# A change to a kernel

A Trainium2 kernel in raw Bass. Each change is traced through the code before it is run; then its result is given, and at the end why.

## The inputs

From the reference program:

~~~python
kernel_name = 'mk_decoder_postln_d1_seqx_r8_c7bbd2'
~~~

The reference program's inputs, by name, type and shape:

~~~text
x: float32 [8, 256, 256]
ctx_2048: float32 [8, 64, 256]
itok_BxS_0_1023: int32 [8, 256]
L0_attn_W_Q: float32 [16, 256, 128]
L0_attn_b_Q: float32 [16, 128]
L0_attn_W_K: float32 [16, 256, 128]
L0_attn_b_K: float32 [16, 128]
L0_attn_W_V: float32 [16, 256, 128]
L0_attn_b_V: float32 [16, 128]
L0_attn_W_O: float32 [16, 128, 256]
L0_attn_b_O: float32 [256]
L0_xattn_W_kvc: float32 [256, 64]
L0_xattn_W_dq: float32 [256, 96]
L0_xattn_W_uq: float32 [96, 2048]
L0_xattn_W_qr: float32 [96, 1024]
L0_xattn_W_uk: float32 [64, 2048]
L0_xattn_W_kr: float32 [64, 64]
L0_xattn_W_uv: float32 [64, 2048]
L0_xattn_W_o: float32 [2048, 256]
L0_ffn_router_w: float32 [8, 256]
L0_ffn_w_gate: float32 [8, 256, 176]
L0_ffn_w_up: float32 [8, 256, 176]
L0_ffn_w_down: float32 [8, 176, 256]
L0_ffn_sw_gate: float32 [256, 704]
L0_ffn_sw_up: float32 [256, 704]
L0_ffn_sw_down: float32 [704, 256]
L0_ffn_shared_gate_w: float32 [256]
~~~

## The kernel

This version passes the check below. Parts that the changes do not touch are left out, as marked.

~~~python
from contextlib import ExitStack
import numpy as np
import concourse.bass as bass
from concourse import mybir
ALU = mybir.AluOpType
ACT = mybir.ActivationFunctionType
F32 = mybir.dt.float32
F32R = mybir.dt.float32r
BF16 = mybir.dt.bfloat16
I32 = mybir.dt.int32
AX_X = mybir.AxisListType.X
P = 128
B, T, D = 8, 256, 256
KC = D // P
TT = T // P
NT = B * TT
H, HD = 16, 128
PAIRS = H // 2
UNITS = 2 * B
# ... lines 20 to 25 stand in the diff
GT = 512
GROUPS = B * T // GT
GTT = GT // P
RING = 4
BIG = 1e30
XSCALE = float(1.0 / np.sqrt(HD + R).astype(np.float32))
EPS = 1e-5
NEG = -1e30
def build(nc, t, out):
    ctx = ExitStack()
    with ctx:
        def sb(name, shape, dt=F32, where=ctx):
            return where.enter_context(nc.sbuf_tensor(name, shape, dt))
        def sem(name):
            return ctx.enter_context(nc.semaphore(name))
        bank = [ctx.enter_context(nc.psum_tensor(f"bank{i}", [P, 512], F32)) for i in range(8)]
        y = sb("y", [P, NT, D])
        xh = sb("xh", [P, KC, B * T], F32R)
        xl = sb("xl", [P, KC, B * T], F32R)
        ident = sb("ident", [P, P])
        ln_stats = sb("ln_stats", [P, NT, 6])
        ln_mv = sb("ln_mv", [P, NT, 2])
        mv_tile = sb("mv_tile", [P, GTT, 2])
        ln_std = sb("ln_std", [P, NT])
# ... lines 50 to 55 stand in the diff
        wuvT = sb("wuvT", [P, H, KVC], where=p0)
        wox = sb("wox", [P, H, D], where=p0)
        ctxT = sb("ctxT", [P, KC, B * KT], where=p0)
        wkvc = sb("wkvc", [P, KC, 2 * KVC], where=p0)
        wkr = sb("wkr", [KVC, 2, 2 * R], where=p0)
        wdq = sb("wdq", [P, KC, QC], where=p0)
        seg_i = sb("seg_i", [P, NT], I32, where=p0)
        seg = sb("seg", [P, NT], where=p0)
# ... lines 64 to 133 left out
        pen2 = sb("pen2", [P, NT, KT], where=p2w)
        p2w.close()
        p3 = ExitStack()
        guraw = sb("guraw", [P, RING, 2, KC, P], where=p3)
        dnraw = sb("dnraw", [P, RING, D], where=p3)
        p3x = ExitStack()
        xs = sb("xs", [P, TT, H, KT], where=p3x)
        xpT = sb("xpT", [P, TT, PAIRS, P], where=p3x)
        VO = sb("VO", [P, PAIRS, D], where=p3x)
        p3x.close()
        guh = sb("guh", [P, CH, 2, KC, P], F32R, where=p3)
# ... lines 145 to 152 stand in the diff
        rcol = [sb(f"rcol{i}", [P, NT], where=p3) for i in range(2)]
        comb = sb("comb", [P, NT, GATES], where=p3)
        crest = [sb(f"crest{i}", [P, NT, GATES], where=p3) for i in range(2)]
# ... lines 156 to 166 stand in the diff
        gu_t = sb("gu_t", [P, 2, GT], where=p3loop)
        hf = sb("hf", [P, 2, GT], where=p3loop)
        hh_ = sb("hh_", [P, 2, GT], F32R, where=p3loop)
        hl_ = sb("hl_", [P, 2, GT], F32R, where=p3loop)
        p3loop.close()
        p3.close()
        bQK, bS = (bank[0], bank[1]), (bank[2], bank[3])
        bT, bZ, bVO = bank[4], (bank[5], bank[7]), bank[6]
        ln_bank = (bank[6], bank[7])
        A_BANKS, KP_BANKS = (0, 1, 3, 4), (2, 0, 5)
        VO_BANKS, ROT_BANKS, F_BANKS = (5, 6, 7, 0), (1, 3, 4, 5), (2, 6)
        ROTS = PAIRS // 2
# ... lines 179 to 222 left out
        xtl_done = sem("xtl_done")
# ... lines 224 to 234 left out
        pre_cp = sem("pre_cp")
        ml_done = sem("ml_done")
        kp_lo = sem("kp_lo")
        at_lo = sem("at_lo")
        kr_mm = sem("kr_mm")
# ... lines 240 to 254 stand in the diff
        r_exp = sem("r_exp")
        comb_mm = sem("comb_mm")
        comb_cp = sem("comb_cp")
        g_done = sem("g_done")
        u_done = sem("u_done")
        k_done = sem("k_done")
        silu_done = sem("silu_done")
        gut_done = sem("gut_done")
        hf_done = sem("hf_done")
# ... lines 264 to 316 left out
        def ln_dve_normalise(dve, n, lo=0, hi=NT):
            if lo == 0:
                dve.wait_ge(std_done, n + 1)
                dve.reciprocal(ln_rstd[:, :], ln_std[:, :]).then_inc(rstd_done, 1)
                dve.wait_ge(rstd_done, n + 1)
            for i in range(lo, hi):
                dve.tensor_scalar(y[:, i, :], y[:, i, :], ln_mv[:, i, 0:1], ln_rstd[:, i:i + 1], ALU.subtract,
                                  ALU.mult).then_inc(xn_done, 1)
        def ln_dve_lo(dve, n, lo=0, hi=B):
            for g in range(lo, hi):
                dve.wait_ge(xth_done, B * n + g + 1)
                cols = slice(g * T, (g + 1) * T)
                dve.tensor_tensor(xl[:, :, cols], ln_bank[g % 2][:, :], xh[:, :, cols].bitcast(F32),
                                  ALU.subtract).then_inc(xtl_done, 1)
        def ln_pe_transpose(pe, n, lo=0, hi=B):
            for g in range(lo, hi):
                if g >= 2:
                    pe.wait_ge(xtl_done, B * n + g - 1)
                for i in range(TT):
                    pe.wait_ge(xn_done, NT * n + g * TT + i + 1)
                    for c in range(KC):
                        ins = pe.transpose(ln_bank[g % 2][:, c * T + i * P:c * T + (i + 1) * P],
                                           y[:, g * TT + i, c * P:(c + 1) * P], ident[:, :])
                ins.then_inc(xt_done, 1)
# ... lines 341 to 343 left out
        def cross_prologue(norm, latent, key_space, rotary):
            norm(0)
            key_space(0)
            key_space(1)
            latent()
            norm(1)
            for g in range(2, B):
                key_space(2 * g - 2)
                key_space(2 * g - 1)
                norm(g)
                if g in (3, 5):
                    rotary(g // 2 - 1)
            key_space(H - 2)
            key_space(H - 1)
            rotary(2)
            rotary(3)
        def cross(eng, prologue, body):
            prologue()
            with eng.Fori(0, B - 1) as b:
# ... lines 363 to 368 stand in the diff
            eng.wait_ge(pt_cp, 2 * NT + 2)
        UP = 2
        def mlp(eng, step, end):
            for s in range(-UP, 0):
                step(0, 0, s, 0, CH)
            for s in range(CH):
                step(0, 0, s, 0, 2 * CH)
            end(0)
            with eng.Fori(1, GROUPS - 1) as g:
                for s in range(CH):
                    step(g * CH, g, s, 0, 2 * CH)
# ... lines 380 to 383 left out
        def rows(c):
            return P if c % CH < CH - 1 else LAST
        def reuse(eng, sem_, base, k):
            if isinstance(base, int) and base + k < 2 and k < CH:
                return
            eng.wait_ge(sem_, base + (k if k % CH == 0 else k - 1))
        block = ctx.enter_context(nc.Block())
        @block.sync
        def _(sp):
            for j in range(4):
                cols = slice(j * 2 * T, (j + 1) * 2 * T)
                sp.dma_start(xraw[:, :, cols], t["xT"][:, :, cols]).then_inc(x_in[j], 16)
                if j == 0:
                    sp.dma_start(qkraw[0][:, :, :], t["wqk"][0]).then_inc(qkraw_in[0], 16)
                    sp.dma_start(cosT[:, :, :], t["cos"]).then_inc(cst_in, 16)
                    sp.dma_start(sinT[:, :, :], t["sin"]).then_inc(cst_in, 16)
                    sp.dma_start(vraw[:, :, :], t["wv"][0]).then_inc(vraw_in, 16)
# ... lines 401 to 406 stand in the diff
                sp.wait_ge(wqk_ready, pair * 2 + 1)
                sp.dma_start(qkraw[0][:, :, :], t["wqk"][pair * 2 + 2]).then_inc(qkraw_in[0], 16)
                sp.wait_ge(wv_ready, pair + 1)
                sp.dma_start(vraw[:, :, :], t["wv"][pair + 1]).then_inc(vraw_in, 16)
                sp.wait_ge(wqk_ready, pair * 2 + 2)
                sp.dma_start(qkraw[1][:, :, :], t["wqk"][pair * 2 + 3]).then_inc(qkraw_in[1], 16)
                sp.wait_ge(wo_ready, pair + 1)
                sp.dma_start(oraw[:, :, :], t["wo"][pair + 1]).then_inc(oraw_in, 16)
            phase_one_over(sp)
            sp.dma_start(wqr[:, :, :], t["wqr"]).then_inc(wqr_in, 16)
            sp.wait_ge(wqrl_done, 1)
            sp.dma_start(xcosQ[:, :], t["xcosQ"]).then_inc(table_in, 16)
            sp.dma_start(xsinQ[:, :], t["xsinQ"]).then_inc(table_in, 16)
            sp.wait_ge(qr_ready, 1)
            sp.wait_ge(a_done, 1)
            sp.wait_ge(pen_step, 5)
            sp.wait_ge(kr_done, 1)
            for c in range(CH):
                if c >= RING:
                    sp.wait_ge(wg_ready, c - RING + 1)
                sp.dma_start(guraw[:, c % RING, :, :, :], t["wgu"][c]).then_inc(raw_in[c % RING], 16)
# ... lines 428 to 436 stand in the diff
            sp.wait_ge(out_done, 16 * GROUPS)
        @block.gpsimd
        def _(pool):
            splits = [0]
            def split(hi, lo, raw, raw_sem, raw_count, number, ready):
# ... lines 442 to 445 left out
                pool.tensor_tensor(lo, raw, hi.bitcast(F32), ALU.subtract).then_inc(ready, 1)
            def split_qk(hh, pair, number):
                split(wqkh[hh][:, :, :], wqkl[hh][:, :, :], qkraw[hh][:, :, :], qkraw_in[hh],
                      (pair + 1) * 16, number, wqk_ready)
            def split_v(pair, number):
                split(wvh[:, :, :], wvl[:, :, :], vraw[:, :, :], vraw_in, (pair + 1) * 16, number, wv_ready)
# ... lines 452 to 457 stand in the diff
                    pool.wait_ge(ropemul_done, base + (k + 1))
                    if not (isinstance(base, int) and base + k < 2):
                        pool.wait_ge(s_done, base + (k - 1))
                    pool.tensor_tensor(qkr[:, k % 2, :, :], rcos[:, k % 2, :, :], rsin[:, k % 2, :, :],
                                       ALU.add).then_inc(rope_done, 1)
# ... lines 463 to 496 left out
            pool.tensor_tensor(pen[:, :, :], every_key, every_seg, ALU.subtract).then_inc(pen_step, 1)
            pool.wait_ge(kr_mul, 2)
            pool.tensor_tensor(krT[:, :, :], krc[:, :, :], krT[:, :, :], ALU.add).then_inc(kr_done, 1)
# ... lines 500 to 502 left out
            pool.tensor_scalar(pen[:, :, :], pen[:, :, :], float(-LOOKBACK), None, ALU.is_lt).then_inc(pen_step, 1)
            pool.wait_ge(pen_step, 3)
            pool.tensor_tensor(pen[:, :, :], pen[:, :, :], pen2[:, :, :], ALU.add).then_inc(pen_step, 1)
            pool.wait_ge(pen_step, 4)
            pool.tensor_scalar(pen[:, :, :], pen[:, :, :], NEG, None, ALU.mult).then_inc(pen_step, 1)
# ... lines 508 to 514 left out
            def subtract(b, j):
                pool.wait_ge(xmax_done, 2 * b + (j + 1))
                pool.tensor_tensor(xs[:, j, :, :], xs[:, j, :, :], xmax[:, j, :].unsqueeze(2).broadcast_to([P, H, KT]),
                                   ALU.subtract).then_inc(xsub_done, 1)
            def prologue():
                rotary(0)
                subtract(0, 0)
            def body(b, more):
                subtract(b, 1)
                if more:
                    rotary(b + 1)
# ... lines 526 to 541 stand in the diff
                pool.wait_ge(dnh_done, c + 1)
                pool.tensor_tensor(dnl[0:r, c, :], dnraw[0:r, c % RING, :], dnh[0:r, c, :].bitcast(F32),
                                   ALU.subtract).then_inc(wg_ready, 1)
        @block.scalar
        def _(act):
# ... lines 547 to 549 left out
            act.dma_start(ident[:, :], t["ident"]).then_inc(cst_in, 16)
            act.dma_start(bo[:, :], t["bo"]).then_inc(cst_in, 16)
            for b in range(B):
                act.wait_ge(x_in[b // 2], 16)
                cols = slice(b * T, (b + 1) * T)
                act.activation(xh[:, :, cols], xraw[:, :, cols], ACT.Copy).then_inc(xh_ready, 1)
# ... lines 556 to 558 left out
            act.activation(identb[:, :], ident[:, :], ACT.Copy).then_inc(consts, 1)
            act.activation(maskb[:, :], maskf[:, :], ACT.Copy).then_inc(consts, 1)
            def step(base, pair, s, lo, hi):
                early = isinstance(base, int) and base == 0
                k = s + QK
                if lo <= k < hi:
# ... lines 565 to 569 left out
                    for j in range(2):
                        col = (pair + ahead) * 4 + (2 * hh + j)
# ... lines 572 to 613 left out
            def key_space(h):
# ... lines 615 to 617 left out
            def latent(b):
                act.wait_ge(a_done, b + 1)
                act.activation(qch[:, :], bank[4][0:QC, 0:T], ACT.Copy).then_inc(qch_done, 1)
# ... lines 621 to 629 left out
            def rotary(b, lo, hi):
                for i in range(lo, hi):
# ... lines 632 to 634 left out
                    src = bank[ROT_BANKS[i]][:, :].rearrange("p (i t) -> p i t", i=2)
# ... lines 636 to 647 left out
            def weighted(b, lo, hi):
                for e in range(lo, hi):
                    act.wait_ge(vo_mm, 4 * b + (e + 1))
                    act.activation(VO[:, 2 * e:2 * e + 2, :], bank[VO_BANKS[e]][:, :], ACT.Copy).then_inc(vo_cp, 1)
            def transposed(b, j):
                for half in range(2):
                    act.wait_ge(e_done, 4 * b + (2 * j + half + 1))
# ... lines 655 to 669 left out
                transposed(b, 1)
                if more:
                    exp(b + 1, 0)
            cross(act, prologue, body)
# ... lines 674 to 703 stand in the diff
                act.wait_ge(mv_done, 2 * NT + g * GTT + GTT)
                act.sem_inc(passed_act, 1)
                cols = bass.ds(g * GTT, GTT)
                act.activation(ln_std[:, cols], ln_mv[:, cols, 1], ACT.Sqrt, bias=eps_t[:, 0:1]).then_inc(std_done, 1)
            def end(g):
                if isinstance(g, int) and g == GROUPS - 1:
# ... lines 710 to 712 left out
        def _(dve):
            for b in range(B):
                dve.wait_ge(xh_ready, b + 1)
                cols = slice(b * T, (b + 1) * T)
                dve.tensor_tensor(xl[:, :, cols], xraw[:, :, cols], xh[:, :, cols].bitcast(F32),
                                  ALU.subtract).then_inc(xl_ready, 1)
            dve.wait_ge(cst_in, 80)
            dve.sem_inc(yadd_done, 1)
            def step(base, pair, s, lo, hi):
                early = isinstance(base, int) and base == 0
                k = s + ROT
                if lo <= k < hi:
# ... lines 725 to 729 left out
                    dve.tensor_tensor(rsin[64:P, k % 2, :, :], qkb[0:64, k % 2, :, :], sinT[0:64, :, :],
                                      ALU.mult).then_inc(ropemul_done, 1)
# ... lines 732 to 760 left out
                if lo <= k < hi:
                    dve.wait_ge(exp_done, base + (k + 1))
                    dve.reciprocal(prec[:, k % 4, :], psums[:, k % 4, :]).then_inc(rec_done, 1)
                    dve.wait_ge(rec_done, base + (k + 1))
                    dve.tensor_scalar(prob[:, k % 4, 0:P], prob[:, k % 4, 0:P], prec[:, k % 4, 0:1], None, ALU.mult)
                    dve.tensor_scalar(prob[:, k % 4, P:3 * P], prob[:, k % 4, P:3 * P], prec[:, k % 4, 1:2],
                                      None, ALU.mult).then_inc(norm_done, 1)
                if s == -1:
                    dve.wait_ge(y_in, 16)
                    for i in range(NT):
                        dve.tensor_tensor(y[:, i, :], y[:, i, :], bo[:, :], ALU.add).then_inc(y_init, 1)
                    dve.wait_ge(y_init, NT)
# ... lines 773 to 777 left out
            for g in range(4):
                dve.wait_ge(pre_cp, g + 2)
                dve.tensor_tensor(AT[KVC:P, 4 * g:4 * g + 4, :], bank[A_BANKS[g]][0:KVC, 0:4 * QC],
                                  AT[0:KVC, 4 * g:4 * g + 4, :].bitcast(F32), ALU.subtract).then_inc(at_lo, 1)
            dve.wait_ge(pre_mm, 5)
            dve.tensor_tensor(kvcl[:, :], bank[2][:, :], kvch[:, :].bitcast(F32), ALU.subtract).then_inc(at_lo, 1)
            for j, (dst, table) in enumerate(((krc[:, :, :], xcosK), (krT[:, :, :], xsinK))):
                dve.wait_ge(kr_mm, j + 1)
                dve.tensor_tensor(dst, bank[(5, 7)[j]][:, :].rearrange("p (b k) -> p b k", b=B),
                                  table[:, :].unsqueeze(1).broadcast_to([P, B, KT]), ALU.mult).then_inc(kr_mul, 1)
            ln_dve_normalise(dve, 0, 0, 6)
            for g in range(4):
                dve.wait_ge(pre_cp, g + 6)
# ... lines 791 to 800 stand in the diff
                                  KPh[:, :, h, :].bitcast(F32), ALU.subtract).then_inc(kp_lo, 1)
            def latent(b):
                dve.wait_ge(qch_done, b + 1)
                dve.tensor_tensor(qcl[:, :], bank[4][0:QC, 0:T], qch[:, :].bitcast(F32), ALU.subtract).then_inc(qcl_done, 1)
            def rotary(b, lo, hi):
                for i in range(lo, hi):
                    dve.wait_ge(swap_cp, b * ROTS + (i + 1))
                    src = bank[ROT_BANKS[i]][:, :].rearrange("p (i t) -> p i t", i=2)
                    both = lambda table: table[:, :].unsqueeze(1).broadcast_to([P, 2, T])
                    dve.tensor_tensor(rq[:, i % 2, 0, :, :], src, both(xcosQ), ALU.mult)
                    dve.tensor_tensor(rq[:, i % 2, 1, :, :], rq[:, i % 2, 1, :, :], both(xsinQ), ALU.mult)\
# ... lines 812 to 817 left out
            def softmax_in(b, j):
                n = 2 * b + (j + 1)
                dve.wait_ge(c_done, n)
                for half in range(2):
                    dve.scalar_tensor_tensor(xs[:, j, 8 * half:8 * half + 8, :],
                                             bank[2 * j + half][:, :].rearrange("p (h k) -> p h k", h=8), XSCALE,
                                             pen[:, bass.ds(2 * b + j, 1), :].broadcast_to([P, 8, KT]),
                                             ALU.mult, ALU.add).then_inc(xs_done, 1)
            def maxima(b, j):
                dve.wait_ge(xs_done, 4 * b + (2 * j + 2))
                dve.tensor_reduce(xmax[:, j, :], xs[:, j, :, :], AX_X, ALU.max).then_inc(xmax_done, 1)
            def softmax_out(b, j):
                n = 2 * b + (j + 1)
                dve.wait_ge(xexp_done, n)
                dve.tensor_reduce(xsum[:, j, :], xs[:, j, :, :], AX_X, ALU.add).then_inc(xsum_done, 1)
                dve.wait_ge(xsum_done, n)
                dve.reciprocal(xrec[:, j, :], xsum[:, j, :]).then_inc(xrec_done, 1)
                dve.wait_ge(xrec_done, n)
                dve.tensor_tensor(xs[:, j, :, :], xs[:, j, :, :], xrec[:, j, :].unsqueeze(2).broadcast_to([P, H, KT]),
                                  ALU.mult).then_inc(xp_ready, 1)
            def add(b, j):
                dve.wait_ge(f_done, 2 * b + (j + 1))
                rows = y[:, bass.ds(2 * b + j, 1), :]
                dve.tensor_tensor(rows, bank[F_BANKS[j]][:, 0:D], rows, ALU.add).then_inc(y2_done, 1)
            def stats(b):
                for j in range(TT):
# ... lines 844 to 846 left out
                dve.wait_ge(stat_done, NT + 2 * b + 2)
                dve.sem_inc(passed_dve, 1)
                for j in range(TT):
                    ins = dve.bn_aggr(mv_tile[:, j, :], ln_stats[:, j, :])
                ins.then_inc(aggr_done, 1)
                dve.wait_ge(aggr_done, b + 1)
# ... lines 853 to 859 stand in the diff
                softmax_in(0, 0)
                maxima(0, 0)
            def body(b, more):
                softmax_in(b, 1)
                if more:
                    latent(b + 1)
# ... lines 866 to 873 left out
                add(b, 0)
                if more:
                    softmax_in(b + 1, 0)
                    maxima(b + 1, 0)
# ... lines 878 to 922 stand in the diff
                    b, r = k % CH % 2, rows(k)
                    dve.wait_ge(silu_done, base + (k + 1))
                    dve.wait_ge(u_done, base + (k + 1))
                    dve.tensor_tensor(gu_t[0:r, b, :], bank[2 + b][0:r, :], act_g[0:r, b, :], ALU.mult).then_inc(gut_done, 1)
                    dve.wait_ge(gut_done, base + (k + 1))
                    dve.wait_ge(k_done, base + (k + 1))
                    reuse(dve, hh_done, base, k)
                    dve.tensor_tensor(hf[0:r, b, :], bank[4 + b][0:r, :], gu_t[0:r, b, :], ALU.mult).then_inc(hf_done, 1)
                    dve.wait_ge(hh_done, base + (k + 1))
                    dve.tensor_tensor(hl_[0:r, b, :], hf[0:r, b, :], hh_[0:r, b, :].bitcast(F32),
# ... lines 933 to 938 stand in the diff
                dve.wait_ge(rstd_done, g + 3)
                for i in range(GTT):
                    rows_ = y[:, bass.ds(g * GTT + i, 1), :]
                    dve.tensor_scalar(rows_, rows_, ln_mv[:, bass.ds(g * GTT + i, 1), 0],
                                      ln_rstd[:, bass.ds(g * GTT + i, 1)], ALU.subtract, ALU.mult).then_inc(xn_done, 1)
            def end(g):
                dve.wait_ge(d_done, g * CH + CH)
                for j in range(2):
                    part = y[:, bass.ds(g * GTT + 2 * j, 2), :]
                    dve.tensor_tensor(part, bank[6 + j][:, :], part, ALU.add).then_inc(y3_done, 1)
                dve.wait_ge(y3_done, g * 2 + 2)
                dve.sem_inc(passed_dve, 1)
                for i in range(GTT):
                    dve.bn_stats(ln_stats[:, i, :], y[:, bass.ds(g * GTT + i, 1), :]).then_inc(stat_done, 1)
                dve.wait_ge(stat_done, 2 * NT + g * GTT + GTT)
# ... lines 954 to 958 left out
                dve.tensor_copy(ln_mv[:, bass.ds(g * GTT, GTT), :], mv_tile[:, :, :]).then_inc(mv_done, GTT)
# ... lines 960 to 963 left out
        def _(pe):
# ... lines 965 to 967 left out
            def three_pass(dst, lh, ll, rh, rl, first, last):
                pe.matmul(dst, lh, rh, start=first, stop=False)
                pe.matmul(dst, ll, rh, start=False, stop=False)
                return pe.matmul(dst, lh, rl, start=False, stop=last)
            def step(base, pair, s, lo, hi):
                early = isinstance(base, int) and base == 0
                k = s + SC
                if lo <= k < hi:
# ... lines 976 to 978 left out
                    dst, r = bS[k % 2], qkr[:, k % 2, :, :]
# ... lines 980 to 984 left out
                if lo <= k < hi:
# ... lines 986 to 992 left out
                    cols = slice(b * T, (b + 1) * T)
                    for j in range(2):
                        dst = bQK[k % 2][:, j * T:(j + 1) * T]
# ... lines 996 to 1000 left out
                    if hh == 0:
# ... lines 1002 to 1007 left out
                        for i in range(TT):
                            rows = slice(b * T + i * P, b * T + (i + 1) * P)
# ... lines 1010 to 1022 left out
                if lo <= k < hi:
# ... lines 1024 to 1029 left out
                    dst, w = bZ[k % 2][:, 0:T], slice(hh * HD, (hh + 1) * HD)
# ... lines 1031 to 1034 left out
                if lo <= k < hi and where(k)[1] == 1:
# ... lines 1036 to 1041 left out
                    for i in range(TT):
                        rows = slice(i * P, (i + 1) * P)
# ... lines 1044 to 1069 left out
            def key_space(h):
# ... lines 1071 to 1076 left out
                dst = bank[KP_BANKS[h % 3]][0:QC, :]
                pe.matmul(dst, AT[:, h, :], kvch[:, :], start=True, stop=False)
                pe.matmul(dst, AT[0:KVC, h, :], kvcl[0:KVC, :], start=False, stop=True).then_inc(pre_mm, 1)
            def latent(b):
                for c in range(KC):
                    ins = three_pass(bank[4][0:QC, 0:T], wdqh[:, c, :], wdql[:, c, :], xh[:, c, bass.ds(b * T, T)],
                                     xl[:, c, bass.ds(b * T, T)], c == 0, c == KC - 1)
                ins.then_inc(a_done, 1)
# ... lines 1085 to 1090 left out
            def scores(b, j):
                rows = slice(j * P, (j + 1) * P)
                for half in range(2):
# ... lines 1094 to 1097 left out
                    dst = bank[2 * j + half]
# ... lines 1099 to 1106 left out
            def transpose(b, j):
                pe.wait_ge(xp_ready, 2 * b + (j + 1))
                for half in range(2):
                    if j == 0:
                        pe.wait_ge(vo_cp, 4 * b + (2 + half))
                    else:
                        pe.wait_ge(pt_cp, 4 * b + (half + 3))
                    for i in range(4):
                        src = xs[:, j, 8 * half + 2 * i:8 * half + 2 * i + 2, :].rearrange("p h k -> p (h k)")
                        ins = pe.transpose(bank[6 + half][:, i * P:(i + 1) * P], src, ident[:, :])
                    ins.then_inc(e_done, 1)
# ... lines 1118 to 1134 left out
            def first_norm(g):
                if g == 1:
                    pe.wait_ge(kr_mul, 2)
                ln_pe_transpose(pe, 0, g, g + 1)
# ... lines 1139 to 1150 left out
            def prologue():
# ... lines 1152 to 1154 left out
                pe.wait_ge(xtl_done, B)
                scores(0, 0)
                scores(0, 1)
            def body(b, more):
# ... lines 1159 to 1173 left out
                transpose(b, 1)
                if more:
                    scores(b + 1, 0)
                output(b, 1)
                if more:
# ... lines 1179 to 1213 stand in the diff
                        for kc in range(KC):
# ... lines 1215 to 1222 stand in the diff
                        .then_inc(k_done, 1)
                k = s
                if lo <= k < hi:
                    b, r = k % 2, rows(k)
                    pe.wait_ge(hl_done, base + (k + 1))
                    if k == 0 and not (isinstance(g, int) and g == 0):
                        pe.wait_ge(y3_done, g * 2)
                    for i in range(GTT):
                        rs = slice(i * P, (i + 1) * P)
                        dst = bank[6 + i // 2][:, i % 2 * D:(i % 2 + 1) * D]
# ... lines 1233 to 1237 left out
def rope_tables():
    inv = (1.0 / np.float32(10000.0) ** (np.arange(0, HD, 2, dtype=np.float32) / HD)).astype(np.float32)
    ang = np.outer(np.arange(T, dtype=np.float32), inv).T
    scale = np.float32(HD ** -0.5)
# ... lines 1242 to 1245 left out
def layout(inp):
# ... lines 1247 to 1257 left out
    a["wo"] = n["L0_attn_W_O"].reshape(PAIRS, 2, HD, D).transpose(0, 2, 1, 3)
    a["bqk"] = np.stack([n["L0_attn_b_Q"][:, perm], n["L0_attn_b_K"][:, perm]], axis=1).reshape(2 * H, HD).T
    a["bv"] = n["L0_attn_b_V"].T
    a["bo"] = np.broadcast_to(n["L0_attn_b_O"], (P, D))
    a["cos"], a["sin"] = rope_tables()
    gate = np.concatenate([n["L0_ffn_w_gate"].transpose(1, 0, 2).reshape(D, E * I), n["L0_ffn_sw_gate"]], axis=1)
    up = np.concatenate([n["L0_ffn_w_up"].transpose(1, 0, 2).reshape(D, E * I), n["L0_ffn_sw_up"]], axis=1)
    down = np.concatenate([n["L0_ffn_w_down"].reshape(E * I, D), n["L0_ffn_sw_down"]], axis=0)
    pad = CH * P - (E * I + SI)
    gu = np.pad(np.stack([gate, up]), ((0, 0), (0, 0), (0, pad)))
# ... lines 1268 to 1274 stand in the diff
    swap = np.concatenate([np.arange(R // 2, R), np.arange(0, R // 2)])
    twice = lambda w, axis=-1: np.concatenate([w, w], axis=axis)
    a["wukT"] = n["L0_xattn_W_uk"].reshape(KVC, H, HD).transpose(2, 1, 0)
    a["wuqT"] = n["L0_xattn_W_uq"].reshape(QC, H, HD).transpose(2, 1, 0)
    a["wuvT"] = n["L0_xattn_W_uv"].reshape(KVC, H, HD).transpose(2, 1, 0)
    a["wox"] = n["L0_xattn_W_o"].reshape(H, HD, D).transpose(1, 0, 2)
    a["ctxT"] = n["ctx_2048"].reshape(B * KT, KC, P).transpose(2, 1, 0)
    a["wkvc"] = twice(n["L0_xattn_W_kvc"].reshape(KC, P, KVC).transpose(1, 0, 2))
    wkr = n["L0_xattn_W_kr"]
    halves = np.concatenate([np.arange(R // 2), np.arange(R // 2), np.arange(R // 2, R), np.arange(R // 2, R)])
# ... lines 1285 to 1290 left out
    for name, count in (("K", KT), ("Q", T)):
        half = R // 2
        inv = (1.0 / np.float32(10000.0) ** (np.arange(half, dtype=np.float32) / half)).astype(np.float32)
# ... lines 1294 to 1306 left out
def kernel(**inputs):
    import concourse.bacc as bacc
    from concourse.bass_utils import run_bass_kernel_spmd
    arrays = layout(inputs)
# ... lines 1311 to 1314 left out
~~~

## The check

Each version is built for the chip and then run in the instruction-level simulator with its race detector on. The run must end, and the outputs must be finite and agree with the reference within bounds. A version can fail by a data race, a semaphore race, a deadlock, NaN or inf, wrong values, a read of memory that it has not written, or a refusal by the build. The simulator fills memory that was never written with NaN and refuses most reads of bytes that still belong to an earlier tile. The race detector takes semaphore waits and drains, with what follows from them, as order. Queue order serves between TensorE's matmuls and transposes, except in the row-tile case below; on another engine it does not order a compute instruction's write after an earlier compute instruction's read, whatever the distance. It also counts as data races, when nothing orders them, two engines on one PSUM bank and 32-partition quadrant, reads included; two matmuls from different row tiles of one tiling mode into one bank and quadrant; and two Pool instructions in which different Q7 cores both read or both write the same 16 partitions, the cores being counted from each operand's start partition. A wait on an engine's compute instruction covers its earlier compute instructions. Most reads of SBUF or PSUM bytes last written under another tensor's name are refused, padding included.

## Change 1, to the kernel above

~~~diff
--- before.py
+++ after.py
@@ -20,6 +20,7 @@
 KT, KVC, QC, R = 64, 64, 96, 64
 LOOKBACK = 8
 E, I, SI = 8, 176, 704
+RW = 16
 GATES = E + 1
 CH = -(-(E * I + SI) // P)
 LAST = E * I + SI - (CH - 1) * P
@@ -50,6 +51,10 @@
         ln_rstd = sb("ln_rstd", [P, NT])
         eps_t = sb("eps_t", [P, 1])
         identb = sb("identb", [P, P], BF16)
+        rwraw = sb("rwraw", [P, KC, RW])
+        rwh = sb("rwh", [P, KC, RW], F32R)
+        rwl = sb("rwl", [P, KC, RW], F32R)
+        enum = sb("enum", [P, E])
         p0 = ExitStack()
         wukT = sb("wukT", [P, H, KVC], where=p0)
         wuqT = sb("wuqT", [P, H, QC], where=p0)
@@ -145,8 +150,6 @@
         gul = sb("gul", [P, CH, 2, KC, P], F32R, where=p3)
         dnh = sb("dnh", [P, CH, D], F32R, where=p3)
         dnl = sb("dnl", [P, CH, D], F32R, where=p3)
-        rwh = sb("rwh", [P, KC, P], F32R, where=p3)
-        rwl = sb("rwl", [P, KC, P], F32R, where=p3)
         lg = sb("lg", [P, NT, GATES], where=p3)
         ex = sb("ex", [P, NT, GATES], where=p3)
         rt = [sb(f"rt{i}", [P, NT, E], where=p3) for i in range(3)]
@@ -156,11 +159,8 @@
         cpart = sb("cpart", [P, NT, 3, GATES], BF16, where=p3)
         combT = sb("combT", [3 * GATES, B * T], BF16, where=p3)
         sel = sb("sel", [3 * GATES, CH * P], BF16, where=p3)
-        enum = sb("enum", [P, E], where=p3)
         p3pre = ExitStack()
         self_ = sb("self_", [3 * GATES, CH * P], where=p3pre)
-        lgT = sb("lgT", [GATES, B * T], where=p3pre)
-        rwraw = sb("rwraw", [P, KC, P], where=p3pre)
         p3pre.close()
         p3loop = ExitStack()
         act_g = sb("act_g", [P, 2, GT], where=p3loop)
@@ -240,15 +240,14 @@
         kr_mul = sem("kr_mul")
         kr_done = sem("kr_done")
         raw_in = [sem(f"raw_in{i}") for i in range(RING)]
-        misc_in = sem("misc_in")
+        router_in = sem("router_in")
+        sel_in = sem("sel_in")
         rwh_done = sem("rwh_done")
         rwl_done = sem("rwl_done")
         sel_done = sem("sel_done")
         guh_done = sem("guh_done")
         dnh_done = sem("dnh_done")
         wg_ready = sem("wg_ready")
-        lgT_mm = sem("lgT_mm")
-        lgT_cp = sem("lgT_cp")
         lg_mm = sem("lg_mm")
         lg_cp = sem("lg_cp")
         r_step = sem("r_step")
@@ -363,6 +362,9 @@
                 body(b, True)
             body(B - 1, False)
         R_STEPS = 24
+        HT = NT // 2
+        LG_BANKS = (5, 4)
+        COMBINE = 10
         def phase_two_over(eng):
             eng.wait_ge(f_done, NT)
             eng.wait_ge(y2_done, NT + 2)
@@ -401,6 +403,8 @@
                     sp.dma_start(qkraw[1][:, :, :], t["wqk"][1]).then_inc(qkraw_in[1], 16)
             sp.dma_start(oraw[:, :, :], t["wo"][0]).then_inc(oraw_in, 16)
             sp.dma_start(y[:, :, :], t["x"]).then_inc(y_in, 16)
+            sp.dma_start(rwraw[:, :, :], t["rw"]).then_inc(router_in, 16)
+            sp.dma_start(enum[:, :], t["enum"]).then_inc(router_in, 16)
             for dst, name in XW:
                 sp.dma_start(dst, t[name]).then_inc(xw_in, 16)
             with sp.Fori(0, PAIRS - 1) as pair:
@@ -428,9 +432,7 @@
                 sp.dma_start(dnraw[0:rows(c), c % RING, :], t["wdn"][c, 0:rows(c), :]).then_inc(raw_in[c % RING], 16)
                 if c == RING - 1:
                     phase_two_over(sp)
-                    sp.dma_start(rwraw[:, :, :], t["rw"]).then_inc(misc_in, 16)
-                    sp.dma_start(self_[:, :], t["sel"]).then_inc(misc_in, 16)
-                    sp.dma_start(enum[:, :], t["enum"]).then_inc(misc_in, 16)
+                    sp.dma_start(self_[:, :], t["sel"]).then_inc(sel_in, 16)
             for g in range(GROUPS):
                 sp.wait_ge(xn_done, 2 * NT + (g + 1) * GTT)
                 sp.dma_start(out[:, g * GTT:(g + 1) * GTT, :], y[:, g * GTT:(g + 1) * GTT, :]).then_inc(out_done, 16)
@@ -452,6 +454,11 @@
             pool.memset(eps_t[:, :], EPS).then_inc(eps_set, 1)
             split_qk(0, 0, 0)
             split_v(0, 1)
+            pool.wait_ge(router_in, 32)
+            pool.tensor_copy(rwh[:, :, :], rwraw[:, :, :]).then_inc(rwh_done, 1)
+            pool.wait_ge(rwh_done, 1)
+            pool.tensor_tensor(rwl[:, :, :], rwraw[:, :, :], rwh[:, :, :].bitcast(F32), ALU.subtract)\
+                .then_inc(rwl_done, 1)
             def step(base, pair, s, lo, hi):
                 k = s + ROT
                 if lo <= k < hi:
@@ -526,16 +533,8 @@
                     subtract(b + 1, 0)
             cross(pool, prologue, body)
             phase_two_over(pool)
-            pool.wait_ge(misc_in, 48)
-            pool.tensor_copy(rwh[:, :, :], rwraw[:, :, :]).then_inc(rwh_done, 1)
-            pool.wait_ge(rwh_done, 1)
-            pool.tensor_tensor(rwl[:, :, :], rwraw[:, :, :], rwh[:, :, :].bitcast(F32), ALU.subtract)\
-                .then_inc(rwl_done, 1)
             for c in range(CH):
                 r = rows(c)
-                pool.wait_ge(raw_in[c % RING], 32 * (c // RING + 1))
-                pool.tensor_copy(guh[:, c, :, :, :], guraw[:, c % RING, :, :, :]).then_inc(guh_done, 1)
-                pool.tensor_copy(dnh[0:r, c, :], dnraw[0:r, c % RING, :]).then_inc(dnh_done, 1)
                 pool.wait_ge(guh_done, c + 1)
                 pool.tensor_tensor(gul[:, c, :, :, :], guraw[:, c % RING, :, :, :], guh[:, c, :, :, :].bitcast(F32),
                                    ALU.subtract)
@@ -674,30 +673,51 @@
             ln_act_std(act, 1)
             ln_act_hi(act, 1)
             phase_two_over(act)
-            act.wait_ge(misc_in, 48)
+            def logits(part):
+                act.wait_ge(lg_mm, (part + 1) * B // 2)
+                rows_ = slice(part * HT, (part + 1) * HT)
+                act.activation(lg[:, rows_, :], bank[LG_BANKS[part]][:, 0:HT * RW]
+                               .rearrange("p (n e) -> p n e", e=RW)[:, :, 0:GATES], ACT.Copy).then_inc(lg_cp, 1)
+            def exps(part):
+                rows_ = slice(part * HT, (part + 1) * HT)
+                act.wait_ge(r_step, part * R_STEPS + 2)
+                act.activation(ex[:, rows_, 0:E], rt[0][:, rows_, :], ACT.Exp)
+                act.activation(ex[:, rows_, E:GATES], lg[:, rows_, E:GATES], ACT.Exp, scale=-1.0).then_inc(r_exp, 1)
+            def combined(part, src):
+                act.wait_ge(comb_mm, part + 1)
+                act.activation(combT[:, part * HT * P:(part + 1) * HT * P], src.bitcast(BF16)[0:3 * GATES, :],
+                               ACT.Copy).then_inc(comb_cp, 1)
+            def split_hi(c):
+                r = rows(c)
+                act.wait_ge(raw_in[c % RING], 32 * (c // RING + 1))
+                act.activation(guh[:, c, :, :, :], guraw[:, c % RING, :, :, :], ACT.Copy).then_inc(guh_done, 1)
+                act.activation(dnh[0:r, c, :], dnraw[0:r, c % RING, :], ACT.Copy).then_inc(dnh_done, 1)
+            AHEAD = RING - 1
+            logits(0)
+            split_hi(0)
+            exps(0)
+            logits(1)
+            act.wait_ge(sel_in, 16)
             act.activation(sel[:, :], self_[:, :], ACT.Copy).then_inc(sel_done, 1)
-            for g in range(GROUPS):
-                act.wait_ge(lgT_mm, g + 1)
-                act.activation(lgT[:, g * GT:(g + 1) * GT], bank[g][0:GATES, :], ACT.Copy).then_inc(lgT_cp, 1)
-            act.wait_ge(lg_mm, 1)
-            act.activation(lg[:, :, :], bank[4][:, 0:NT * GATES], ACT.Copy).then_inc(lg_cp, 1)
-            act.wait_ge(r_step, 2)
-            act.activation(ex[:, :, 0:E], rt[0][:, :, :], ACT.Exp)
-            act.activation(ex[:, :, E:GATES], lg[:, :, E:GATES], ACT.Exp, scale=-1.0).then_inc(r_exp, 1)
-            for j in range(2):
-                act.wait_ge(comb_mm, j + 1)
-                act.activation(combT[:, j * 1024:(j + 1) * 1024], bank[5 + j].bitcast(BF16)[0:3 * GATES, :],
-                               ACT.Copy).then_inc(comb_cp, 1)
+            split_hi(1)
+            combined(0, bank[LG_BANKS[0]])
+            exps(1)
+            for c in range(2, AHEAD):
+                split_hi(c)
             def step(base, g, s, lo, hi):
                 k = s + UP
                 if lo <= k < hi:
                     b, r = k % CH % 2, rows(k)
+                    if isinstance(base, int) and base + k == COMBINE:
+                        combined(1, bank[4 + b])
                     act.wait_ge(g_done, base + (k + 1))
                     reuse(act, gut_done, base, k)
                     act.activation(act_g[0:r, b, :], bank[b][0:r, :], ACT.Silu).then_inc(silu_done, 1)
                     act.wait_ge(hf_done, base + (k + 1))
                     reuse(act, d_done, base, k)
                     act.activation(hh_[0:r, b, :], hf[0:r, b, :], ACT.Copy).then_inc(hh_done, 1)
+                    if isinstance(base, int) and base + k + AHEAD < CH:
+                        split_hi(k + AHEAD)
                 if s == 4 and not (isinstance(g, int) and g == 0):
                     std(g - 1)
             def std(g):
@@ -791,10 +811,10 @@
                 dve.tensor_tensor(Ml[:, 2 * g:2 * g + 2, :], bank[A_BANKS[g]][:, :], Mh[:, 2 * g:2 * g + 2, :].bitcast(F32),
                                   ALU.subtract).then_inc(ml_done, 1)
             dve.sem_inc(y2_done, 2)
-            def first_norm(g):
+            def norm(n, g):
                 if g < B - 3:
-                    ln_dve_normalise(dve, 0, 2 * g + 6, 2 * g + 8)
-                ln_dve_lo(dve, 0, g, g + 1)
+                    ln_dve_normalise(dve, n, 2 * g + 6, 2 * g + 8)
+                ln_dve_lo(dve, n, g, g + 1)
             def key_space(h):
                 dve.wait_ge(pre_cp, h + 10)
                 dve.tensor_tensor(KPl[:, :, h, :], bank[KP_BANKS[h % 3]][0:QC, :].rearrange("p (b k) -> p b k", b=B),
@@ -853,7 +873,7 @@
                 dve.tensor_copy(ln_mv[:, bass.ds(2 * b, 2), :], mv_tile[:, 0:2, :]).then_inc(mv_done, 2)
             def prologue():
                 dve.wait_ge(table_in, 32)
-                cross_prologue(first_norm, lambda: latent(0), key_space,
+                cross_prologue(lambda g: norm(0, g), lambda: latent(0), key_space,
                                lambda i: rotary(0, i, i + 1))
                 keys_of(0)
                 dve.wait_ge(pen_step, 5)
@@ -878,45 +898,63 @@
                 add(b, 1)
                 stats(b)
             cross(dve, prologue, body)
-            ln_dve_normalise(dve, 1)
-            ln_dve_lo(dve, 1)
+            ln_dve_normalise(dve, 1, 0, 6)
+            for g in range(B):
+                norm(1, g)
             count = [0]
             def then(ins):
                 count[0] += 1
                 ins.then_inc(r_step, 1)
                 dve.wait_ge(r_step, count[0])
-            wide = [P, NT, E]
+            wide = [P, HT, E]
             bc = lambda a: a.unsqueeze(2).broadcast_to(wide)
             enum_b = enum[:, :].unsqueeze(1).broadcast_to(wide)
-            logit = lg[:, :, 0:E]
-            dve.wait_ge(lg_cp, 1)
-            dve.wait_ge(misc_in, 48)
-            then(dve.tensor_reduce(rcol[0][:, :], logit, AX_X, ALU.max))
-            then(dve.tensor_tensor(rt[0][:, :, :], logit, bc(rcol[0][:, :]), ALU.subtract))
-            then(dve.tensor_scalar(rt[1][:, :, :], rt[0][:, :, :], 0.0, float(E), ALU.is_lt, ALU.mult))
-            then(dve.tensor_tensor(rt[1][:, :, :], rt[1][:, :, :], enum_b, ALU.add))
-            then(dve.tensor_reduce(rcol[0][:, :], rt[1][:, :, :], AX_X, ALU.min))
-            then(dve.tensor_tensor(rt[1][:, :, :], enum_b, bc(rcol[0][:, :]), ALU.is_equal))
-            then(dve.scalar_tensor_tensor(rt[2][:, :, :], rt[1][:, :, :], -BIG, logit, ALU.mult, ALU.add))
-            then(dve.tensor_reduce(rcol[0][:, :], rt[2][:, :, :], AX_X, ALU.max))
-            then(dve.tensor_tensor(rt[2][:, :, :], rt[2][:, :, :], bc(rcol[0][:, :]), ALU.is_lt))
-            then(dve.scalar_tensor_tensor(rt[2][:, :, :], rt[2][:, :, :], float(E), enum_b, ALU.mult, ALU.add))
-            then(dve.tensor_reduce(rcol[0][:, :], rt[2][:, :, :], AX_X, ALU.min))
-            then(dve.tensor_tensor(rt[2][:, :, :], enum_b, bc(rcol[0][:, :]), ALU.is_equal))
-            then(dve.tensor_tensor(rt[2][:, :, :], rt[2][:, :, :], rt[1][:, :, :], ALU.add))
-            dve.wait_ge(r_exp, 1)
-            then(dve.tensor_tensor(rt[2][:, :, :], rt[2][:, :, :], ex[:, :, 0:E], ALU.mult))
-            then(dve.tensor_reduce(rcol[0][:, :], rt[2][:, :, :], AX_X, ALU.add))
-            then(dve.reciprocal(rcol[1][:, :], rcol[0][:, :]))
-            then(dve.tensor_tensor(comb[:, :, 0:E], rt[2][:, :, :], bc(rcol[1][:, :]), ALU.mult))
-            then(dve.tensor_scalar(rcol[0][:, :], ex[:, :, E], 1.0, None, ALU.add))
-            then(dve.reciprocal(comb[:, :, E], rcol[0][:, :]))
-            then(dve.tensor_copy(cpart[:, :, 0, :], comb[:, :, :]))
-            then(dve.tensor_tensor(crest[0][:, :, :], comb[:, :, :], cpart[:, :, 0, :], ALU.subtract))
-            then(dve.tensor_copy(cpart[:, :, 1, :], crest[0][:, :, :]))
-            then(dve.tensor_tensor(crest[1][:, :, :], crest[0][:, :, :], cpart[:, :, 1, :], ALU.subtract))
-            then(dve.tensor_copy(cpart[:, :, 2, :], crest[1][:, :, :]))
+            def half(part, *arrays):
+                return [a[:, part * HT:(part + 1) * HT] for a in arrays]
+            def route_maxima(part):
+                l, r0, col = half(part, lg, rt[0], rcol[0])
+                dve.wait_ge(lg_cp, part + 1)
+                then(dve.tensor_reduce(col, l[:, :, 0:E], AX_X, ALU.max))
+                then(dve.tensor_tensor(r0, l[:, :, 0:E], bc(col), ALU.subtract))
+            def route_first(part):
+                r0, r1, col = half(part, rt[0], rt[1], rcol[0])
+                then(dve.tensor_scalar(r1, r0, 0.0, float(E), ALU.is_lt, ALU.mult))
+                then(dve.tensor_tensor(r1, r1, enum_b, ALU.add))
+                then(dve.tensor_reduce(col, r1, AX_X, ALU.min))
+                then(dve.tensor_tensor(r1, enum_b, bc(col), ALU.is_equal))
+            def route_second(part):
+                l, r1, r2, col = half(part, lg, rt[1], rt[2], rcol[0])
+                then(dve.scalar_tensor_tensor(r2, r1, -BIG, l[:, :, 0:E], ALU.mult, ALU.add))
+                then(dve.tensor_reduce(col, r2, AX_X, ALU.max))
+                then(dve.tensor_tensor(r2, r2, bc(col), ALU.is_lt))
+                then(dve.scalar_tensor_tensor(r2, r2, float(E), enum_b, ALU.mult, ALU.add))
+                then(dve.tensor_reduce(col, r2, AX_X, ALU.min))
+                then(dve.tensor_tensor(r2, enum_b, bc(col), ALU.is_equal))
+                then(dve.tensor_tensor(r2, r2, r1, ALU.add))
+            def route_weights(part):
+                r2, x, w, col, inv = half(part, rt[2], ex, comb, rcol[0], rcol[1])
+                dve.wait_ge(r_exp, part + 1)
+                then(dve.tensor_tensor(r2, r2, x[:, :, 0:E], ALU.mult))
+                then(dve.tensor_reduce(col, r2, AX_X, ALU.add))
+                then(dve.reciprocal(inv, col))
+                then(dve.tensor_tensor(w[:, :, 0:E], r2, bc(inv), ALU.mult))
+                then(dve.tensor_scalar(col, x[:, :, E], 1.0, None, ALU.add))
+                then(dve.reciprocal(w[:, :, E], col))
+            def route_parts(part):
+                w, c0, c1, parts = half(part, comb, crest[0], crest[1], cpart)
+                then(dve.tensor_copy(parts[:, :, 0, :], w))
+                then(dve.tensor_tensor(c0, w, parts[:, :, 0, :], ALU.subtract))
+                then(dve.tensor_copy(parts[:, :, 1, :], c0))
+                then(dve.tensor_tensor(c1, c0, parts[:, :, 1, :], ALU.subtract))
+                then(dve.tensor_copy(parts[:, :, 2, :], c1))
+            dve.wait_ge(router_in, 32)
+            route_maxima(0)
+            route_first(0)
+            route_second(0)
+            route_weights(0)
+            route_parts(0)
             assert count[0] == R_STEPS
+            route_maxima(1)
             def step(base, g, s, lo, hi):
                 k = s + UP
                 if lo <= k < hi:
@@ -933,6 +971,15 @@
                                       ALU.subtract).then_inc(hl_done, 1)
                 if s == 5 and not (isinstance(g, int) and g == 0):
                     normalise(g - 1)
+                if isinstance(g, int) and g == 0:
+                    if s == 0:
+                        route_first(1)
+                    if s == 2:
+                        route_second(1)
+                    if s == 4:
+                        route_weights(1)
+                    if s == 6:
+                        route_parts(1)
             def normalise(g):
                 dve.wait_ge(std_done, g + 3)
                 dve.reciprocal(ln_rstd[:, bass.ds(g * GTT, GTT)], ln_std[:, bass.ds(g * GTT, GTT)]).then_inc(rstd_done, 1)
@@ -1179,35 +1226,37 @@
                     scores(b + 1, 1)
             cross(pe, prologue, body)
             pe.wait_ge(y2_done, NT + 2)
-            ln_pe_transpose(pe, 1)
-            pe.wait_ge(xtl_done, 2 * B)
+            def logits(g):
+                pe.wait_ge(xtl_done, B + g + 1)
+                for i in range(TT * g, TT * g + TT):
+                    cols = slice(i * P, (i + 1) * P)
+                    dst = bank[LG_BANKS[i // HT]][:, i % HT * RW:(i % HT + 1) * RW]
+                    for c in range(KC):
+                        ins = three_pass(dst, xh[:, c, cols], xl[:, c, cols], rwh[:, c, :], rwl[:, c, :],
+                                         c == 0, c == KC - 1)
+                ins.then_inc(lg_mm, 1)
             pe.wait_ge(rwl_done, 1)
-            for g in range(GROUPS):
-                cols = slice(g * GT, (g + 1) * GT)
-                for c in range(KC):
-                    ins = three_pass(bank[g][:, :], rwh[:, c, :], rwl[:, c, :], xh[:, c, cols], xl[:, c, cols],
-                                     c == 0, c == KC - 1)
-                ins.then_inc(lgT_mm, 1)
-            for i in range(NT):
-                pe.wait_ge(lgT_cp, i // GTT + 1)
-                ins = pe.transpose(bank[4][:, i * GATES:(i + 1) * GATES], lgT[:, i * P:(i + 1) * P],
-                                   ident[0:GATES, 0:GATES])
-            ins.then_inc(lg_mm, 1)
-            def combined():
-                pe.wait_ge(r_step, R_STEPS)
-                for i in range(NT):
-                    j, n = i // 8, i % 8
-                    ins = pe.transpose(bank[5 + j].bitcast(BF16)[0:3 * GATES, n * P:(n + 1) * P],
-                                       cpart[:, i, :, :].rearrange("p a e -> p (a e)"), identb[:, :])
-                    if n == 7:
-                        ins.then_inc(comb_mm, 1)
-                pe.wait_ge(comb_cp, 2)
-                pe.wait_ge(sel_done, 1)
+            for g in range(B):
+                ln_pe_transpose(pe, 1, g, g + 1)
+                if g >= 1:
+                    logits(g - 1)
+            logits(B - 1)
+            def combined(part, dst):
+                pe.wait_ge(r_step, (part + 1) * R_STEPS)
+                for n in range(HT):
+                    ins = pe.transpose(dst.bitcast(BF16)[0:3 * GATES, n * P:(n + 1) * P],
+                                       cpart[:, part * HT + n, :, :].rearrange("p a e -> p (a e)"), identb[:, :])
+                ins.then_inc(comb_mm, 1)
             def step(base, g, s, lo, hi):
                 k = s + UP
                 if lo <= k < hi:
                     c, b, r = k % CH, k % CH % 2, rows(k)
                     cols = bass.ds((g + k // CH) * GT, GT)
+                    first = isinstance(base, int) and base + k == 0
+                    second = isinstance(base, int) and base + k == COMBINE
+                    if second:
+                        reuse(pe, hf_done, base, k)
+                        combined(1, bank[4 + b])
                     pe.wait_ge(wg_ready, c + 1)
                     for j, used in ((0, silu_done), (1, gut_done)):
                         reuse(pe, used, base, k)
@@ -1215,8 +1264,12 @@
                             ins = three_pass(bank[2 * j + b][0:P, :], guh[:, c, j, kc, 0:P], gul[:, c, j, kc, 0:P],
                                              xh[:, kc, cols], xl[:, kc, cols], kc == 0, kc == KC - 1)
                         ins.then_inc((g_done, u_done)[j], 1)
-                    if isinstance(base, int) and base + k == 0:
-                        combined()
+                    if first:
+                        combined(0, bank[LG_BANKS[0]])
+                        pe.wait_ge(lg_cp, 2)
+                        pe.wait_ge(sel_done, 1)
+                    if first or second:
+                        pe.wait_ge(comb_cp, 1 if first else 2)
                     reuse(pe, hf_done, base, k)
                     pe.sem_inc(passed_pe, 1)
                     pe.matmul(bank[4 + b][:, :], sel[:, c * P:(c + 1) * P], combT[:, cols], start=True, stop=True)\
@@ -1268,7 +1321,7 @@
     a["wgu"] = gu.reshape(2, KC, P, CH, P).transpose(3, 2, 0, 1, 4)
     a["wdn"] = np.pad(down, ((0, pad), (0, 0))).reshape(CH, P, D)
     rw = np.concatenate([n["L0_ffn_router_w"].T, n["L0_ffn_shared_gate_w"][:, None]], axis=1)
-    a["rw"] = np.pad(rw, ((0, 0), (0, P - GATES))).reshape(KC, P, P).transpose(1, 0, 2)
+    a["rw"] = np.pad(rw, ((0, 0), (0, RW - GATES))).reshape(KC, P, RW).transpose(1, 0, 2)
     expert = np.minimum(np.arange(CH * P) // I, E)
     a["sel"] = np.tile((expert[None, :] == np.arange(GATES)[:, None]).astype(np.float32), (3, 1))
     a["enum"] = np.broadcast_to(np.arange(E, dtype=np.float32), (P, E))
~~~

### Trace

1. The hunks in order.
 - `RW = 16` is added.
 - `rwraw`, `rwh`, `rwl` ([P, KC, 16]) and `enum` move to the outer context; the `p3` copies and `lgT` go.
 - `misc_in` becomes `router_in` and `sel_in`; `lgT_mm` and `lgT_cp` go.
 - `HT` = 8, `LG_BANKS` = (5, 4), `COMBINE` = 10 are added.
 - SP loads the router early and `self_` late.
 - Pool splits the router weights early and loses the `guh`/`dnh` copies.
 - ACT gains `logits`, `exps`, `combined`, `split_hi`.
 - DVE interleaves the second norm and halves the routing.
 - PE computes logits directly into banks 5 and 4 and transposes combine weights at k = 0 and k = 10.
 - The host pads `rw` to 16.

2. Constants: NT = 16, CH = ceil((1408 + 704)/128) = 17 with LAST = 64, GATES = 9, GROUPS = 4. `rw` becomes [256, 16], reshaped (2, 128, 16) and transposed to [128, 2, 16], which matches `rwraw`. Space: the outer additions are 3·128 + 32 = 416 bytes per partition. Inside `p3`, 2·1024 bytes go for `rwh`/`rwl`, and more in `p3pre`. The p0/p1 phase grows by 416 bytes; its total cannot be formed from the printed lines.

3. Router load. SP gives `router_in` 16 twice, and Pool waits 32, the full total, so both DMAs have landed. Pool writes `rwh` by `tensor_copy` to F32R, waits `rwh_done` 1, then subtracts into `rwl`. Both are SBUF operands. PE waits `rwl_done` 1, which covers the earlier `rwh`. DVE waits `router_in` 32 before `enum`. Can Pool stall SP here? The router DMAs precede `XW` and wait on nothing visible. This closes.

4. Old `misc_in` waits. ACT waits `sel_in` 16 for `self_`, whose DMA follows `phase_two_over(sp)`, at c = 3. Does overlay `p3pre`/`p3loop` storage conflict? `self_` shares bytes with `act_g` and its siblings. The first Silu follows `activation(sel, self_)` on ACT. It also waits for `g_done` 1, and PE does not wait for `sel_done` before the first gate matmuls. Is ACT's write of `act_g` ordered after ACT's own read of `self_`? Queue order on ACT does not order a compute instruction's write after an earlier compute instruction's read. For k = 0, ACT waits `g_done` 1 only, and `reuse` returns. But before step 0, ACT executes `combined(0, ...)`, waiting `comb_mm` 1, and `exps(1)`, waiting `r_step` 26. Neither depends on `sel_done`.

5. Where does the old code order that pair? Old PE waited `sel_done` only inside `combined()` at k = 0, after `g_done` had been issued; old ACT waited `comb_mm` 2 before Silu. The `comb_mm` chain passes through `lg_cp` and `r_exp` on ACT, both after the `sel` activation in the old order: sel, lgT_cp, lg_cp, r_exp, then DVE, then `comb_mm`. A wait on an engine's compute instruction covers its earlier compute instructions, so old `lg_cp` covered the `sel` read. In the new order the ACT sequence is logits(0), split_hi(0), exps(0), logits(1), sel, split_hi(1), combined(0), exps(1), split_hi(2). Which later ACT increments are waited on by something that ACT waits on before Silu 0?

6. ACT increments after `sel`: `guh_done` 2 and `dnh_done` 2 from split_hi(1), `comb_cp` 1, `r_exp` 2, then `guh_done` 3 and `dnh_done` 3. ACT's waits after these: `raw_in[1]` 32, `comb_mm` 1, `r_step` 26, `raw_in[2]` 32, `g_done` 1. Taking each:
 - `raw_in` for c = 1, 2 comes from DMAs issued before c = RING, with no wait on `wg_ready`.
 - `comb_mm` 1 depends on `r_step` 24, which depends on `r_exp` 1, before `sel`.
 - `r_step` 26 depends on `lg_cp` 2, from logits(1), which is also before `sel`.
 - `g_done` 1 follows `wg_ready` 1 and the xh/xl waits. Pool's `wg_ready` 1 needs `guh_done` 1 and `dnh_done` 1, from split_hi(0), before `sel`. PE order puts gate 0 before `pe.wait_ge(sel_done, 1)`.
 So no wait in this list covers the `sel` read.

7. Question: do `self_` and `act_g` overlap? `p3pre.close()` precedes `p3loop` and `act_g` is the first tensor of `p3loop`, so by stack allocation both start at the same address. `self_` is 17·128·4 = 8704 bytes on partitions 0–26; `act_g` is 2·512·4 = 4096 bytes on all partitions. The overlap is certain if the allocator releases in stack order, which is the only purpose of the close. The old layout put `self_` first in `p3pre` too, so the overlap is not new; only its ordering is.

8. Is the pair nevertheless ordered by ACT itself? The read is `act.activation(sel[:, :], self_[:, :], ACT.Copy)`; the later write is `act.activation(act_g[0:r, b, :], bank[b][0:r, :], ACT.Silu)`. The Trainium skill calls the ACT queue strict FIFO in issue, but the check states that queue order off TensorE does not order a compute instruction's write after an earlier compute instruction's read, whatever the distance. An explicit wait must close it. After the `sel` copy, `passed_act` is incremented only in `std`, later. `gu_t`, by DVE, starts 4096 bytes in and overlaps the first tail of `self_`: bytes 4096–8191. Its writer waits `silu_done` 1, a later ACT instruction, which covers the `sel` read by the earlier-instructions rule. `hf` begins at 8192 and is written after `gut_done`. So only `act_g` is exposed: `act_g[:, 0]` at k = 0 overlaps bytes 0–2047, on partitions 0–26.

9. Could some ACT wait inside step k = 0 help? The order is `wait_ge(g_done, 1)`, `reuse` (returns, since base + k < 2), Silu. `COMBINE` does not apply. PE's `g_done` 1 increments before `combined(0)`. PE waits before gate 0: `wg_ready` 1 and the `xtl_done` chain, up to 2B, through DVE. Nothing of `sel_done`. Thus no path closes the pair.

10. Remaining places. Bank 5 logits: PE writes part 0 of bank 5, ACT copies on `lg_mm` 4 = (0+1)·8//2; PE then writes bank 4 for i ≥ 8, on another bank. `combined(0)` writes bank 5 after `r_step` 24, itself after `lg_cp` 1. Bank 4 at k = 0 is written after `lg_cp` 2. At k = 10, `reuse(pe, hf_done, 0, 10)` waits 9, freeing bank 4 from k = 8; ACT copies on `comb_mm` 2, and PE waits `comb_cp` 2. DVE routing: s = 6 finishes `r_step` 48 after k = 8, before k = 10 needs the combine; PE at k = 10 is two ahead of s = 8, so DVE does not wait on it. ACT at k = 10 waits `comb_mm` 2 with no cycle, and `r_exp` 2 came before the loop.

11. Columns for combine: group 0 and group 1 use combT columns 0–1023, part 0; `second` at k = 10 precedes groups 2–3. `split_hi(k + 3)` for k up to 13 covers c = 3..16; its raw slots are refilled on `wg_ready`, supplied by Pool. PE at k = 3 needs `wg_ready` 4, which needs split_hi(3) at ACT k = 0; this closes.

12. The deciding place is the `self_` read against the `act_g` write: the removed order through `lg_cp` and `r_exp` has no substitute ahead of Silu 0. Timing cannot excuse it, since the detector counts order only. No deadlock or wrong index was found. The forecast is a data race, short of certainty because lines around the loop and norms are left out.

Verdict before the run: it fails with a data race (chance of passing: 20 in 100).

### Result

The version failed with a data race.

~~~text
RaceCondition: Single-core race (core 0)
WRITE(act_g) without proper synchronization with prior op READ(self_) which is Activation instruction #1098, but this WRITE is only synchronized with Activation instructions through #1097.
Prior Instruction I-1540 : ACT Activation wait:S[sel_in]>=16 out=[dt.bfloat16@sel_set:[[2176, 27], [1, 2176]]] in=[dt.float32@self__set:[[2176, 27], [1, 2176]], 0, 1, 0] func=ActivationFunctionType.Copy  update:S[sel_done]++1
Current Instruction I-1553 : ACT Activation wait:S[g_done]>=1 out=[dt.float32@act_g_set:[[1024, 128], [1, 512]]] in=[dt.float32@bank0_set:[[512, 128], [1, 512]], 0, 1, 0] func=ActivationFunctionType.Silu  update:S[silu_done]++1
~~~

## Trying a fix

Steps 6 to 9 and 12 found this: I-1540, the `self_` read that is Activation instruction #1098 and raises `sel_done`, is uncovered at I-1553, the Silu writing `act_g` after `g_done` 1, synchronized only through #1097. ACT must wait for `sel_done` before its loop.

~~~diff
--- before.py
+++ after.py
@@ -705,4 +705,5 @@
             for c in range(2, AHEAD):
                 split_hi(c)
+            act.wait_ge(sel_done, 1)
             def step(base, g, s, lo, hi):
                 k = s + UP
~~~

The wait counts the only increment of `sel_done`, raised by the `self_` read itself, so every later Silu is ordered after it. DVE's writes of `gu_t` and `hf` follow through `silu_done` and `gut_done`. No deadlock arises: ACT already waited for `sel_in` before that read, and nothing later on ACT is needed to complete it. The risk left is a second race hidden behind this one, in the halved routing or in left-out lines. Chance of passing: 85 in 100.

The patched version passed the check.

The run confirms the added wait; the patched version was not run on a chip. The patch cures the fault: the Silu and all later ACT work now wait for the `self_` read, and no part of the change is given up. "ACT must wait" is too strong: `pe.wait_ge(sel_done, 1)` before PE's first gate matmul would order the pair through `g_done`. Moving the `sel_in` wait and the `sel` copy above `logits(1)` would order it too: `lg_cp` 2 would then cover the read, and ACT waits `r_step` 26, which follows `lg_cp` 2, before its first Silu.

## Why change 1 failed

The rule is the check's: off TensorE, queue order does not order a compute instruction's write after an earlier compute instruction's read. Before the change, ACT's own `comb_mm` wait protected the pair, since it led back through `r_exp` and `lg_cp` to ACT instructions issued after the `sel` copy.

On a chip harm is unlikely (not run). The Trainium skill's page on PSUM calls ScalarE's queue strict FIFO, its ScalarE page has back-to-back ACTIVATEs overlap by about 93 ns, and seven activations stand between the pair. In the failing version this was likely a fault for the checker only.

The trace in hindsight. The forecast of a data race was right. Step 6 decided it: it listed ACT's waits after the `sel` copy and found none that covers it. Step 5 named what had protected the pair, and step 8 rightly left `act_g` alone exposed, since `gu_t`'s writer waits `silu_done` 1.

Step 7 assumed stack-order release; the message, naming `act_g` against `self_`, settles that overlap. It also settles step 12's doubt whether left-out lines might order the pair. Step 2 could not form the p0/p1 total from the printed lines; the failing and the patched version were both built and run with the added 416 bytes, so these fit. The patched version passed, so the feared second race did not show.

To carry over. When instructions on a non-TensorE engine are reordered around a read of a buffer whose bytes a later tensor reuses, and the same engine overwrites those bytes, list its waits and drains after the read, up to and including the wait of the first overwrite. Check that a drain stands there, or that one wait traces back to a compute instruction of that engine at or after the read.
